# A change to a kernel

A Trainium2 kernel in raw Bass. Each change is traced through the code before it is run; then its result is given, and at the end why.

## The inputs

From the reference program:

~~~python
kernel_name = 'mk_xattn_seq_d1_seqx_r4_582dd6'
~~~

The reference program's inputs, by name, type and shape:

~~~text
x: float32 [8, 256, 1024]
ctx_4096: float32 [8, 256, 1024]
L0_xattn_Wq: float32 [1024, 1024]
L0_xattn_Aq: float32 [1024, 16]
L0_xattn_Bq: float32 [16, 1024]
L0_xattn_Wk: float32 [1024, 256]
L0_xattn_Ak: float32 [1024, 16]
L0_xattn_Bk: float32 [16, 256]
L0_xattn_Wv: float32 [1024, 256]
L0_xattn_Av: float32 [1024, 16]
L0_xattn_Bv: float32 [16, 256]
L0_xattn_Wo: float32 [1024, 1024]
L0_xattn_Ao: float32 [1024, 16]
L0_xattn_Bo: float32 [16, 1024]
~~~

## The kernel

This version passes the check below. Parts that the changes do not touch are left out, as marked.

~~~python
from contextlib import ExitStack
import concourse.bass as bass
from concourse import mybir
P = 128
NB = 8
S = 256
D = 1024
KT = D // P
HD = 32
NG = 8
GH = 4
KV = NG * HD
R = 4
LORA_SCALE = 2.0
SCORE_SCALE = float(HD) ** -0.5
SLOTS = 4 * NG
# ... lines 17 to 28 left out
DMA = 16
# ... lines 30 to 34 left out
PROLOGUE = [("k", 0, 0), ("k", 1, 0), ("q", 0, 0), ("v", 0, 0), ("q", 1, 0), ("q", 2, 0),
# ... lines 36 to 38 left out
BODY = [("q", 4, 0), ("q", 5, 0), ("q", 6, 0), ("q", 7, 0), ("k", 0, 1), ("k", 1, 1),
        ("q", 0, 1), ("q", 1, 1), ("q", 2, 1), ("q", 3, 1), ("v", 0, 1), ("v", 1, 1)]
LAST = [g for g in BODY if g[2] == 0]
PRO = len(PROLOGUE)
PER = len(BODY)
SPLITS_PER = sum(g[0] != "v" for g in BODY)
# ... lines 45 to 51 stand in the diff
OUT_SLOT = 18
OUT_STEPS = (2, 2, 5, 5, 5, 5, 5, 5, 5, 5, 4, 6, 6, 6, 6, 6, 6, 6, 6)
# ... lines 54 to 61 left out
WEAVE = (((),) + ((("v", 3),),) * 3 + ((("q", 3),),) * 3 + ((("q", 6),),)
         + ((("q", 9),), (("v", 9),), (("v", 6), ("n", 3)), (("n", 9),), (("n", 9),), (("n", 9),), (("n", 9),), (("n", 9),)))
# ... lines 64 to 70 stand in the diff
            return ctx.enter_context(nc.sbuf_tensor(name, shape, dt))
        def sem(name):
            return ctx.enter_context(nc.semaphore(name))
        w_hl = [sb("w_hi", [P, KT, D], F32R), sb("w_lo", [P, KT, D], F32R)]
        wkv_both = sb("wkv_both", [P, 2, KT, 2 * KV], F32R)
        x_both = sb("x_both", [P, 2, KT, S], F32R)
        c_both = sb("c_both", [P, 2, KT, S], F32R)
# ... lines 78 to 85 left out
        stage = sb("stage", [P, 2 * D], F32)
        lora_o_sb = sb("lora_o", [P, 2, D], F32R)
# ... lines 88 to 99 left out
        p1_copy = sb("p1_copy", [P, 512], F32)
        pt_flat = probs_t[:].rearrange("p a b c d -> p (a b c d)")
        w_raw = [pt_flat[:, 512 * i:512 * (i + 1)] for i in range(8)] + [
            stage[:, D + 512 * i:D + 512 * (i + 1)] for i in range(2)]
        w_raw_o = [stage[:, 512 * i:512 * (i + 1)] for i in range(4)] + [raw[:, i, :] for i in range(4)]
        def rows_of(tile, rows):
            return tile[0:rows].rearrange("p a b -> p (a b)")
        stack_a = [rows_of(q_stack[:, 0], KV_ROWS), rows_of(q_stack[:, 2], Q_ROWS)]
        stack_b = [rows_of(k_stack[:, 0:2], KV_ROWS), rows_of(q_stack[:, 3], Q_ROWS)]
        a_raw = [[rows_of(t, rows) for t in pair] for pair, rows in (((v_new, v_sb), KV_ROWS), ((ctx_stage, turned_sb), Q_ROWS))]
        b_raw = [rows_of(scales, KV_ROWS), stage[0:Q_ROWS, 0:D]]
        lora_o = [lora_o_sb[:, i, :] for i in range(2)]
# ... lines 112 to 117 left out
        wo_forms = {"B11": [t[:, 0:4, :] for t in wkv_hl], "B21": [t[:, 4:8, :] for t in wkv_hl],
                    "B12": [t[:, 0:4, 512:1024] for t in w_hl], "B22": [t[:, 4:8, 512:1024] for t in w_hl],
                    "T1": [t[:].rearrange("p (a b) n -> p a (b n)", b=2) for t in c_hl],
                    "T2": [t[:, 0:4, 512:1024] for t in w_hl],
                    "T3": [w_hl[1][:, 4 * i:4 * i + 4, 0:512] for i in range(2)],
# ... lines 123 to 129 stand in the diff
        u2, u3 = (t2_raw[:, i, :] for i in range(2))
        x_rows = [stage[:, D * i:D * (i + 1)] for i in range(2)]
        out_rows = [raw[:, 2 * i:2 * i + 2, :].rearrange("p a b -> p (a b)") for i in range(2)]
        banks = ctx.enter_context(nc.psum_tensor("banks", [P, 8, 512], F32))
        score_banks = [banks[:, i, :] for i in (0, 1, 5)]
        st_bank = [banks[:, 2 + i, :] for i in range(2)]
        ctx_bank = banks[:, 4, :]
        proj_bank = [banks[:, 6 + i, :] for i in range(2)]
# ... lines 138 to 147 stand in the diff
        k_stored = [sem(f"k_stored{i}") for i in range(2)]
        k_stacked = [sem(f"k_stacked{i}") for i in range(2)]
# ... lines 150 to 164 left out
        fold_mm = sem("fold_mm")
        w_summed = sem("w_summed")
# ... lines 167 to 172 stand in the diff
        x_ready = sem("x_ready")
        proj_mm = sem("proj_mm")
        proj_hi = sem("proj_hi")
        proj_part = sem("proj_part")
        proj_out = sem("proj_out")
# ... lines 178 to 193 left out
        ctx_done = sem("ctx_done")
# ... lines 195 to 207 left out
        o_mm = sem("o_mm")
        o_out = sem("o_out")
# ... lines 210 to 221 stand in the diff
            i = s % SLOTS
            return s - (2 if i < 2 else 5 if i == 2 else 3) + 1
        def split_number(i, n):
            return n * SPLITS_PER + (SPLITS_PRO + sum(g[0] != "v" for g in BODY[:i]))
# ... lines 226 to 242 stand in the diff
            return sum(not pe_adds(i) for i in range(f + 1))
        def adds_to(f):
            return sum(pe_adds(i) for i in range(f + 1))
        def sum_of(f):
            return w_sum[:, (sums_to(f) - 1) % SUM_RING, :]
        def lows_done(engine, f):
            engine.wait_ge(w_lo_dve, adds_to(f))
# ... lines 250 to 272 stand in the diff
            return banks[:, PRODUCTS[p][2], :]
        def products_to(v, p):
# ... lines 275 to 289 left out
        def need(engine, semaphore, value):
            if not isinstance(value, int) or value > 0:
                engine.wait_ge(semaphore, value)
        @block.sync
        def _(sp):
            def wait(semaphore, value):
                sp.wait_ge(semaphore, value)
                if not isinstance(value, int):
                    sp.sem_inc(sp_waits, 1)
            def load_inputs(src, b, j):
                sp.dma_start(raw[:, j, :], src[b, :, 2 * S * j:2 * S * (j + 1)]).then_inc(raw_in[j], DMA)
            def load_w(f):
                if f < FOLD_Q:
# ... lines 303 to 318 stand in the diff
                    wait(st_mm, st_before)
                for r, part in enumerate((0, 1, 0)):
                    sp.dma_start(q_stack[HD * r:HD * (r + 1), g % RING].bitcast(F32),
                                 q_dram[g % 4, part].rearrange("(c p) n -> p c n", c=GH)).then_inc(q_stacked[g % RING], DMA)
            def load_ctx(v, i):
                parts = ctx_dram[v].rearrange("(a h) p n -> h p a n", h=2)
                for h in range(2):
                    sp.dma_start(ctx_raw[i][:, :, S * h:S * (h + 1)], parts[h]).then_inc(ctx_in[i], DMA)
            def send_q(g, count):
                wait(proj_out, count)
                sp.dma_start(q_dram[g % 4].rearrange("h p n -> p h n"),
                             q_stage[:, g % 2].bitcast(F32)).then_inc(q_stored[g % 2], DMA)
            def send_k(m, count):
                wait(proj_out, count)
                sp.dma_start(k_dram[m].rearrange("h p n -> p h n"),
                             k_stage[:, m].bitcast(F32)).then_inc(k_stored[m], DMA)
            def stack_k(m, fills, st_before):
                wait(k_stored[m], fills * DMA)
                if not isinstance(st_before, int) or st_before > 0:
                    wait(st_mm, st_before)
                for r, part in enumerate((0, 0, 1)):
                    sp.dma_start(k_stack[HD * r:HD * (r + 1), 4 * m:4 * m + 4].bitcast(F32),
                                 k_dram[m, part].rearrange("(c p) n -> p c n", c=4)).then_inc(k_stacked[m], DMA)
            def load_stack(n, a, b):
                for i in range(2):
                    sp.dma_start(a_raw[n][i], a[:, 512 * i:512 * (i + 1)]).then_inc(lora_in[n], DMA)
                sp.dma_start(b_raw[n], b).then_inc(lora_in[n], DMA)
# ... lines 346 to 392 left out
            def body(b, first, last):
                unit0 = b * NG
                group0 = b * PER + PRO
                st0 = b * SLOTS
                fills = b * 4
                def place_of(g):
                    return (b, g) if g >= 0 else (b - 1, g + NG)
                def store_ctx(g):
                    wait(ctx_done, unit0 + (g + 1))
                    v, n = place_of(g)
                    rows = P // 2 * (n % 2)
                    sp.dma_start(ctx_dram[v, n - n % 2:n - n % 2 + 2, rows:rows + P // 2],
                                 ctx_stage[:, g % 2]).then_inc(ctx_stored[g % 2], DMA)
                def store_pair(g):
                    if first and g < 0:
                        return
                    wait(ctx_done, unit0 + (g + 2))
                    v, n = place_of(g)
                    for i in range(2):
                        sp.dma_start(ctx_dram[v, n + i], ctx_stage[:, i]).then_inc(ctx_stored[i], DMA)
                def load_x(*chunks):
                    for j in chunks:
                        wait(c_ready, b * 4 + (j + 5))
                        load_inputs(xt, b + 1, j)
                def put_rows(g):
                    wait(turned_out, unit0 + (g + 2))
                    rows = r_dram[g % 4]
                    if unit0 + g < PAIRED:
                        rows = rows.rearrange("(j h) n -> h j n", h=2)
                    sp.dma_start(rows, turned_sb[KM:KM + GH, (g + 1) % 2]).then_inc(r_stored[g % 2], DMA)
                def spread(g):
                    if first and g < 0:
                        return
                    wait(r_stored[g % 2], b * (4 * DMA) + DMA * (g // 2 + 1))
                    if unit0 + g < PAIRED:
                        need(sp, ctx_done, unit0 + (g - g % 2))
                        rows = P // 2 * (g % 2)
                        sp.dma_start(scales[rows:rows + P // 2].rearrange("p a n -> p (a n)"),
                                     r_dram[g % 4].rearrange("(j h) n -> j (h n)", h=2).unsqueeze(1).broadcast_to([2, HD, 2 * S])
                                     ).then_inc(r_spread[g % 2], DMA)
                        return
                    need(sp, ctx_done, unit0 + (g - 1))
                    sp.dma_start(scales[:, g % 2], r_dram[g % 4].unsqueeze(1).broadcast_to([GH, HD, S])
                                 ).then_inc(r_spread[g % 2], DMA)
                def send(i):
                    kind, g, _ = BODY[i] if not last else LAST[i]
                    if kind == "q":
                        send_q(g, group0 + (i + 1))
                    else:
# ... lines 442 to 529 stand in the diff
                put_rows(3)
# ... lines 531 to 536 stand in the diff
                put_rows(4)
                late_loads(12, 13)
                spread(4)
                late_loads(14)
                store_ctx(3)
                put_rows(5)
                late_loads(15)
                for i in range(2):
                    wait(ctx_stored[i], DMA * (1 + 3 * NG // 2))
# ... lines 546 to 558 left out
                for i in range(2):
                    wait(ctx_stored[i], DMA * (1 + 4 * NG // 2))
                wait(o_ready, 4)
                load_ctx(3, 1)
            def store_first(h):
                wait(o_out, 3 + h)
                sp.dma_start(out[0, P * h:P * (h + 1), :], x_rows[h]).then_inc(out_stored[h], DMA)
# ... lines 566 to 574 left out
            for h in range(2):
                wait(o_out, 7 + h)
                sp.dma_start(out[1, P * h:P * (h + 1), :], out_rows[h]).then_inc(out_stored[h], DMA)
                load_rows(2, h)
            def out_batch(v):
                if v + 2 < NB:
                    wait(form_lo, products_to(v, P4))
                    load_ctx(v + 2, v % 2)
                for h in range(2):
                    wait(o_out, 4 * v + 3 + h)
                    sp.dma_start(out[v, P * h:P * (h + 1), :], out_rows[h]).then_inc(out_stored[h], DMA)
# ... lines 586 to 588 left out
            for n, (h, half) in enumerate(((0, 0), (1, 1), (0, 1), (1, 0))):
                cols = slice(512 * half, 512 * (half + 1))
                wait(o_out, 4 * (NB - 1) + n + 1)
                sp.dma_start(out[NB - 1, P * h:P * (h + 1), cols], out_rows[h][:, cols]).then_inc(out_stored[h], DMA)
            for h in range(2):
                wait(out_stored[h], DMA * (NB + 2))
        @block.gpsimd
        def _(pool):
            for i, (tile, value) in enumerate(((ident, 1.0), (half_ident, 0.5))):
                nc.gpsimd.memset(tile[:], 0.0).then_inc(ident_zero, 1)
                pool.wait_ge(ident_zero, i + 1)
                nc.gpsimd.affine_select(out=tile[:], in_=tile[:], compare_op=ALU.not_equal, fill=value,
                                        base=0, pattern=[[-1, P]],
                                        channel_multiplier=1).then_inc(ident_ready, 1)
            def w_low(f):
# ... lines 604 to 609 stand in the diff
                pool.wait_ge(stack_hi_act, 2 * n + 1)
                nc.gpsimd.tensor_tensor(stack_b[n][b_rows], b_raw[n][b_rows], stack_b[n][b_rows],
                                        ALU.subtract).then_inc(stack_lo_pool, 1)
                pool.wait_ge(stack_lo_pool, 2 * n + 1)
                pool.wait_ge(stack_hi_act, 2 * n + 2)
                nc.gpsimd.tensor_tensor(stack_a[n][rows, 512:], a_raw[n][1][rows], stack_a[n][rows, 512:],
                                        ALU.subtract).then_inc(stack_lo_pool, 1)
# ... lines 617 to 633 left out
            pool.wait_ge(w_lo_pool, sums_to(FOLD_O - 1))
            def input_high(parts, j, fills, hi_done, hi_count):
                hi = parts[0][:, 2 * j:2 * j + 2, :].rearrange("p a b -> p (a b)")
                pool.wait_ge(raw_in[j], fills * DMA)
# ... lines 638 to 647 left out
            def build_stack_o(step):
# ... lines 649 to 651 left out
                if step < 3:
                    raw_part, part, i = ((o_b, b_dst, step), (o_b, b_dst, step), (o_a, a_dst, 0))[step]
                    cols = slice(512 * i, 512 * (i + 1))
                    nc.gpsimd.tensor_tensor(part[:, cols], raw_part[:, cols], ones[:, 0:1].broadcast_to([P, 2 * S]),
                                            ALU.mult).then_inc(lora_o_part, 1)
# ... lines 657 to 659 left out
                else:
                    kind, i = divmod(step - 3, 2)
                    rows = (slice(32, 64), slice(96, 128), slice(64, 128))[kind]
                    raw_part, part = (o_b, b_dst) if kind < 2 else (o_a, a_dst)
# ... lines 664 to 667 left out
            def place_max(b, u, hp):
# ... lines 669 to 671 left out
                nc.gpsimd.tensor_tensor(q_stack[rows, u % RING, heads],
                                        turned_sb[rows, u % 2].unsqueeze(1).broadcast_to([M_ROWS, 2, S]),
                                        head_mask[rows, heads].unsqueeze(2).broadcast_to([M_ROWS, 2, S]),
                                        ALU.mult).then_inc(max_placed, 1)
                pool.wait_ge(max_placed, b * (2 * NG) + (2 * u + hp + 1))
            def slot(b, s, first, last):
                u, c = divmod(s, 4)
                if s == 14 and not last:
                    pool.wait_ge(proj_mm, b * PER + (PRO + BODY.index(("q", 7, 0)) + 1))
                    next_high(b, 0)
                if c == TURN and u >= 0 and not (last and u >= NG):
# ... lines 683 to 691 stand in the diff
                        pool.wait_ge(proj_mm, b * PER + PRO)
                    input_split(c_hl, j, b * 2 + 3, c_hi_done, b * 4 + (j + 5), c_ready)
                if s == 5:
                    pool.wait_ge(proj_out, b * PER + PRO)
                    need(pool, ctx_mm, b * NG)
                    nc.gpsimd.tensor_tensor(v_sb[:], v_new[:], ones[:, 0:2].unsqueeze(2).broadcast_to([P, 2, KV]), ALU.mult).then_inc(v_moved, 1)
# ... lines 698 to 700 left out
                if first and s in LORA_O_SLOTS:
                    build_stack_o(LORA_O_SLOTS.index(s))
# ... lines 703 to 719 left out
            def add_rows(v):
                def add(i, l, what):
                    x = row_quarter(x_rows, i, l)
                    nc.gpsimd.tensor_tensor(x, x, what, ALU.add).then_inc(rows_added, 1)
# ... lines 724 to 739 left out
        def _(act):
            def high(parts, j, done, fills):
                act.wait_ge(raw_in[j], fills * DMA)
                nc.scalar.activation(parts[0][:, 2 * j:2 * j + 2, :].rearrange("p a b -> p (a b)"),
                                     raw[:, j, :], ACT.Copy).then_inc(done, 1)
            def w_high(f):
                if pe_adds(f):
                    act.wait_ge(fold_mm, f + 1)
                    nc.scalar.activation(w_piece(f, 0), fold_bank(f), ACT.Copy,
                                         scale=LORA_SCALE).then_inc(w_hi_done, 1)
# ... lines 750 to 755 stand in the diff
                    if stored is not None:
                        act.wait_ge(q_stored[i % 2], stored)
                    nc.scalar.activation(q_stage[:, i % 2, 0, :], proj_bank[bank][:, 0:S],
                                         ACT.Copy).then_inc(proj_hi, 1)
                else:
                    if stored is not None:
                        act.wait_ge(k_stored[i], stored)
                    nc.scalar.activation(k_stage[:, i, 0, :], proj_bank[bank][:, 0:S],
                                         ACT.Copy, scale=-SCORE_SCALE).then_inc(proj_hi, 1)
# ... lines 765 to 775 left out
            def exp_turned(b, u, j):
# ... lines 777 to 779 left out
                if j == 0:
                    need(act, ctx_mm, contexts_before(n))
                    if n == 1:
                        act.wait_ge(w_lo_pool, sums_to(FOLD_O - 1))
# ... lines 784 to 815 left out
            def proj_highs(b, s, last):
                for i, (kind, gi, nxt) in enumerate(LAST if last else BODY):
                    if end_slot(i, last) + 1 == s and kind != "v":
                        fills = b * 4 + (4 * nxt + gi // 2) if kind == "q" else b + 1
                        proj_high(kind, gi, i % 2, b * PER + (PRO + i), fills * DMA)
            def slot(b, s, first, last):
# ... lines 822 to 831 left out
                    proj_high("q", 3, EARLY % 2, EARLY, DMA)
# ... lines 833 to 841 stand in the diff
                        nc.scalar.activation(o_parts[1][0][:, 2 * j:2 * j + 2, :].rearrange("p a b -> p (a b)"),
                                             ctx_raw[1][:, j, :], ACT.Copy).then_inc(first_hi, 1)
            for s in range(-AHEAD, FIRST + SLOTS):
                slot(0, s, True, False)
            for b in range(1, NB - 1):
                for s in range(FIRST, FIRST + SLOTS):
                    slot(b, s, False, False)
            for s in range(FIRST, SLOTS + 4):
                slot(NB - 1, s, False, True)
            def t_high(name, raw_tile, steps):
                act.wait_ge(t_step, steps)
                nc.scalar.activation(wo_forms[name][0], raw_tile, ACT.Copy).then_inc(t_hi, 1)
            def form_high(v, p):
# ... lines 855 to 859 left out
                else:
                    act.wait_ge(form_added, 4 * (v - 2) + ADDED.index(name) + 1)
                nc.scalar.activation(form(p, 0), form_source(v, p), ACT.Copy).then_inc(form_hi, 1)
            def copy_first(v):
# ... lines 864 to 866 left out
                nc.scalar.activation(p1_copy[:], product_bank(P1), ACT.Copy).then_inc(copied, 1)
            act.wait_ge(st_mm, NB * SLOTS)
# ... lines 869 to 879 left out
            for i in range(2):
                act.wait_ge(q_stored[i], NB * 4 * DMA)
# ... lines 882 to 891 left out
        def _(dve):
            def build_stack(n):
                rows = slice(32, KV_ROWS - 32) if n == 0 else slice(32, 48)
                dve.wait_ge(lora_in[n], DMA * 3)
                nc.vector.tensor_copy(stack_a[n][:, 0:512], a_raw[n][0]).then_inc(stack_hi_dve, 1)
                dve.wait_ge(stack_hi_dve, n + 1)
                nc.vector.tensor_tensor(stack_a[n][rows, 0:512], a_raw[n][0][rows], stack_a[n][rows, 0:512],
                                        ALU.subtract).then_inc(stack_lo_dve, 1)
            def w_total(f):
                dve.wait_ge(fold_mm, f + 1)
                dve.wait_ge(*w_landed(f))
                if sums_to(f) > SUM_RING:
                    dve.wait_ge(w_lo_pool, sums_to(f) - SUM_RING)
# ... lines 905 to 914 stand in the diff
                    out=w_piece(f, 1), in0=fold_bank(f), scalar=LORA_SCALE, in1=w_piece(f, 0),
                    op0=ALU.mult, op1=ALU.subtract).then_inc(w_lo_dve, 1)
            def narrow_low(kind, i, bank, group_id, splits, moves):
                src = proj_bank[bank][:, 0:S]
                if kind == "v":
                    dve.wait_ge(proj_mm, group_id + 1)
                    need(dve, v_moved, moves)
                    nc.vector.tensor_copy(v_new[:, i, :], src).then_inc(proj_out, 1)
                elif kind == "k":
                    dve.wait_ge(proj_hi, splits)
                    nc.vector.scalar_tensor_tensor(
                        out=k_stage[:, i, 1, :], in0=src, scalar=-SCORE_SCALE, in1=k_stage[:, i, 0, :],
                        op0=ALU.mult, op1=ALU.subtract).then_inc(proj_out, 1)
                else:
                    dve.wait_ge(proj_hi, splits)
                    nc.vector.tensor_tensor(q_stage[:, i % 2, 1, :], src, q_stage[:, i % 2, 0, :],
                                            ALU.subtract).then_inc(proj_out, 1)
            def proj_low(kind, i, bank, group_id, splits, moves):
                main, minor = (proj_bank[bank][:, S * n:S * (n + 1)] for n in range(2))
                if kind == "v":
                    dve.wait_ge(proj_mm, group_id + 1)
# ... lines 936 to 938 left out
                    nc.vector.tensor_tensor(v_new[:, i, :], minor, v_new[:, i, :], ALU.add).then_inc(proj_out, 1)
# ... lines 940 to 1047 left out
            def first_rows(j):
                half, qh = divmod(j, 2)
                cols = slice(512 * half, 512 * (half + 1))
                dve.wait_ge(rows_in[qh], DMA)
                dve.wait_ge(o_mm, j + 1)
                nc.vector.tensor_tensor(x_rows[qh][:, cols], first_out_bank(j), x_rows[qh][:, cols],
                                        ALU.add).then_inc(o_out, 1)
            def first_low(j):
                hi, lo = (t[:, 2 * j:2 * j + 2, :].rearrange("p a b -> p (a b)") for t in o_parts[1])
                dve.wait_ge(first_hi, j + 1)
                nc.vector.tensor_tensor(lo, ctx_raw[1][:, j, :], hi, ALU.subtract).then_inc(o_ready, 1)
            def t1_piece(n):
# ... lines 1060 to 1066 stand in the diff
                    if kt == 0:
                        dve.wait_ge(ctx_mm, (NB - 1) * NG + 7)
                    dve.wait_ge(t_step, n - 3)
                    nc.vector.tensor_tensor(t1_raw[:, kt, :], t3_raw[:, kt, :],
                                            wo_forms["B11"][0][:, kt, :].bitcast(F32), ALU.subtract).then_inc(t_step, 1)
                else:
                    dve.wait_ge(t_step, n - 3)
                    nc.vector.tensor_tensor(t1_raw[:, kt, :], t1_raw[:, kt, :],
                                            wo_forms["B11"][1][:, kt, :].bitcast(F32), ALU.subtract).then_inc(t_step, 1)
# ... lines 1076 to 1080 left out
            def t_low(name, raw_tile, highs):
                dve.wait_ge(t_hi, highs)
                nc.vector.tensor_tensor(wo_forms[name][1], raw_tile, wo_forms[name][0], ALU.subtract).then_inc(t_lo, 1)
            def form_low(v, p):
                dve.wait_ge(form_hi, products_to(v, p))
                nc.vector.tensor_tensor(form(p, 1), form_source(v, p), form(p, 0), ALU.subtract).then_inc(form_lo, 1)
            def slot(b, s, first, last):
                u, c = divmod(s, 4)
                if last:
                    if s in OUT_ROWS:
                        first_rows(OUT_ROWS.index(s))
# ... lines 1092 to 1096 left out
                if c == 0 and here:
                    split_max(b, u)
# ... lines 1099 to 1108 stand in the diff
                    if b * NG + u - 2 >= PAIRED:
                        normalize(b, u - 2)
                    elif u % 2 and b * NG + u - 3 >= 0:
                        normalize_pair(b, u - 3)
                if last:
                    if s - 1 in FIRST_SPLIT:
                        first_low(FIRST_SPLIT.index(s - 1))
# ... lines 1116 to 1138 left out
            def plain_rows(n):
                half, h = 1 - n // 2, n % 2
# ... lines 1141 to 1187 left out
            for i in range(2):
                dve.wait_ge(ctx_stored[i], DMA * (1 + NB * NG // 2))
# ... lines 1190 to 1207 left out
            for v in range(2, NB):
                for p in range(7):
                    take_product(v, p)
                    if v + 1 < NB:
                        form_low(v + 1, p)
# ... lines 1213 to 1224 stand in the diff
                if pe_adds(f):
                    pe.wait_ge(*w_landed(f))
                if f < FOLD_Q:
# ... lines 1228 to 1239 stand in the diff
                if kind == "q":
                    still, moving = w_hl[w_part][:, kt, P * i:P * (i + 1)], x_hl[t_part][:, kt, :]
                elif kind == "k":
                    still, moving = wkv_hl[w_part][:, kt, P * i:P * (i + 1)], c_hl[t_part][:, kt, :]
                else:
                    still, moving = c_hl[t_part][:, kt, P * i:P * (i + 1)], wkv_hl[w_part][:, kt, KV:2 * KV]
                mm = nc.tensor.matmul(proj_bank[bank][:, 0:S], still, moving, start=(k == 0), stop=(k == GROUP_MM - 1))
                if k == GROUP_MM - 1:
                    mm.then_inc(proj_mm, 1)
            def group_step(kind, i, bank, k):
                kt, piece = divmod(k, 3)
# ... lines 1251 to 1253 left out
                part = int(piece == narrow)
# ... lines 1255 to 1266 left out
                if k == GROUP_MM - 1:
                    mm.then_inc(proj_mm, 1)
# ... lines 1269 to 1296 left out
            def context(b, u):
# ... lines 1298 to 1301 left out
                for t in range(2):
                    for h in range(GH):
                        last = nc.tensor.matmul(
                            ctx_bank[HD * h:HD * (h + 1), 0:S],
                            v_sb[:, t, HD * (u % NG):HD * (u % NG + 1)],
                            p_buf(b * NG + u)[:, t, h, :], start=(t == 0), stop=(t == 1),
                            tile_position=(0, HD * h))
# ... lines 1309 to 1314 stand in the diff
                for t in range(2):
                    for k in range(4):
                        g, j = u + k // 2, k % 2
                        last = nc.tensor.matmul(
                            ctx_bank[HD * k:HD * (k + 1), :].rearrange("p (h n) -> p h n", h=2),
# ... lines 1320 to 1323 left out
            def out_step(i, bank, qh, half, k):
                kt, product = divmod(k, 3)
# ... lines 1326 to 1343 left out
            def early_step(n):
                j, k = divmod(n, GROUP_MM)
                kind, i, _ = PROLOGUE[j]
                if k == 0 and j >= 2:
                    pe.wait_ge(proj_out, j - 1)
# ... lines 1349 to 1359 left out
            for n, pieces in enumerate(WEAVE):
                if n == 4:
                    pe.wait_ge(stack_lo_pool, 4)
                fold_mms(FOLD_Q + n)
                for group, steps in pieces:
                    for _ in range(steps):
                        early_step(starts[group])
                        starts[group] += 1
# ... lines 1368 to 1380 stand in the diff
                    lo = EARLY_FILL * (s + AHEAD)
                    groups, todo = PROLOGUE[EARLY:], range(lo, lo + EARLY_FILL)
                else:
                    fill = LAST_FILL if last else FILL
                    lo = fill * (s - FIRST)
                    groups, todo = LAST if last else BODY, range(lo, lo + fill)
                for k in todo:
                    j, step = divmod(k, GROUP_MM)
                    if j >= len(groups):
                        break
                    kind, i, nx = groups[j]
# ... lines 1392 to 1399 stand in the diff
                        inputs_ready(kind, i, step, b + 1)
                    (narrow_step if last or s < FIRST else group_step)(kind, i, j % 2, step)
                if c == 0:
                    if b * NG + u - 2 >= PAIRED:
                        context(b, u - 2)
                    elif u % 2 and b * NG + u - 3 >= 0:
# ... lines 1406 to 1408 left out
                if last:
                    for step in out_group(s):
                        j, k = divmod(step, GROUP_MM)
# ... lines 1412 to 1426 stand in the diff
            for b in range(1, NB - 1):
                for s in range(FIRST, FIRST + SLOTS):
                    slot(b, s, False, False)
            for s in range(FIRST, SLOTS + 5):
                slot(NB - 1, s, False, True)
            pe.wait_ge(o_ready, 4)
            for n in range(4):
                if n == 2:
                    pe.wait_ge(ctx_done, NB * NG)
                for k in range(GROUP_MM):
                    out_step(1, out_bank(n), n % 2, 1 - n // 2, k)
            def product(v, p):
# ... lines 1439 to 1442 left out
                if v == 2 and p in (P1, P7):
                    pe.wait_ge(o_out, 4 if p == P1 else 8)
# ... lines 1445 to 1449 left out
                for k in range(12):
                    kt, part = divmod(k, 3)
# ... lines 1452 to 1508 left out
~~~

## The check

Each version is built for the chip and then run in the instruction-level simulator with its race detector on. The run must end, and the outputs must be finite and agree with the reference within bounds. A version can fail by a data race, a semaphore race, a deadlock, NaN or inf, wrong values, a read of memory that it has not written, or a refusal by the build. The simulator fills memory that was never written with NaN and refuses most reads of bytes that still belong to an earlier tile.

## Change 1, to the kernel above

~~~diff
--- before.py
+++ after.py
@@ -45,7 +45,9 @@
 SPLITS_PRO = sum(g[0] != "v" for g in PROLOGUE)
 assert PER * GROUP_MM == SLOTS * FILL
 FOLD_KV, FOLD_Q, FOLD_O = 0, KT, 3 * KT
-FOLDS = 5 * KT
+WO_TILES = 2 * KT
+FOLD_AT, FOLD_PACE = 9, 8
+FOLD_BATCHES = 4
 WARM_UP = 32
 FOLD_SLOTS = (4, 5, 8, 9, 12, 13, 16, 17) + tuple(range(20, 28))
 LAST_FILL = 6
@@ -64,7 +66,7 @@
 W_RING = 10
 KV_ROWS, Q_ROWS = 96, 80
 SUM_RING = 4
-PAIRED = NB * NG - NG - 2
+PAIRED = NB * NG - NG
 def xattn(nc, xt, ct, xn, wq, wkv, wo, akv, bkv, aq, bq, a4o, b4o, out):
     with ExitStack() as ctx:
         def sb(name, shape, dt):
@@ -123,7 +125,7 @@
                     "T4": [t[:].rearrange("p (a b) n -> p a (b n)", b=2) for t in x_hl]}
         t3_raw = w_sum
         t1_raw, t2_raw = (probs_t[:, i].rearrange("p a b n -> p (a b n)").rearrange("p (a n) -> p a n", a=4)
-                          for i in (1, 0))
+                          for i in range(2))
         p_room = [probs_t[:, 0], probs_t[:, 1],
                   w_sum[:].rearrange("p a b -> p (a b)").rearrange("p (t h n) -> p t h n", t=2, h=GH)]
         t4_raw = t1_raw
@@ -138,10 +140,11 @@
         q_dram = nc.dram_tensor("q_parts", [4, 2, P, S], F32, kind="Internal").ap()
         k_dram = nc.dram_tensor("k_parts", [2, 2, P, S], F32, kind="Internal").ap()
         r_dram = nc.dram_tensor("r_rows", [4, GH, S], F32, kind="Internal").ap()
+        wo_dram = nc.dram_tensor("wo_sums", [WO_TILES, P, 512], F32, kind="Internal").ap()
         ctx_dram = nc.dram_tensor("context", [NB, NG, P, S], F32, kind="Internal").ap()
         raw_in = [sem(f"raw_in{i}") for i in range(4)]
         w_in = [sem(f"w_in{i}") for i in range(W_RING)]
-        wo_in = [sem(f"wo_in{i}") for i in range(4)]
+        wo_in = [sem(f"wo_in{i}") for i in range(8)]
         lora_in = [sem(f"lora_in{i}") for i in range(3)]
         q_stored = [sem(f"q_stored{i}") for i in range(2)]
         q_stacked = [sem(f"q_stacked{i}") for i in range(RING)]
@@ -167,6 +170,13 @@
         w_hi_done = sem("w_hi_done")
         w_lo_dve = sem("w_lo_dve")
         w_lo_pool = sem("w_lo_pool")
+        wo_raw_in = sem("wo_raw_in")
+        wo_folded = sem("wo_folded")
+        wo_summed = sem("wo_summed")
+        wo_kept = sem("wo_kept")
+        wo_hi_dve = sem("wo_hi_dve")
+        wo_hi_act = sem("wo_hi_act")
+        wo_lo = sem("wo_lo")
         c_hi_done = sem("c_hi_done")
         c_ready = sem("c_ready")
         x_hi_done = sem("x_hi_done")
@@ -210,12 +220,10 @@
         block = ctx.enter_context(nc.Block())
         def p_buf(n):
             if n >= PAIRED:
-                return p_room[(n + 1) % 2]
+                return p_room[n % 2]
             return p_room[(n + 1) % 3]
         def contexts_before(n):
-            if n >= PAIRED:
-                return n - 1
-            return n - 1 if n % 2 else n - 2
+            return n - 1 if n % 2 or n > PAIRED else n - 2
         def score_bank(s):
             return score_banks[s % SLOTS % 30 % 3]
         def bank_freed(s):
@@ -226,17 +234,26 @@
         def end_slot(i, last=False):
             return FIRST + (GROUP_MM * (i + 1) - 1) // (LAST_FILL if last else FILL)
         def fold_tile(f):
-            base = FOLD_Q if f < FOLD_O else FOLD_O
-            return (f - base) % KT, (f - base) // KT
+            return (f - FOLD_Q) % KT, (f - FOLD_Q) // KT
         def w_raw_of(f):
-            return w_raw[f % W_RING] if f < FOLD_O else w_raw_o[f % 4 + 4 * (f >= FOLD_O + KT)]
+            return w_raw[f % W_RING]
+        def wo_home(n):
+            return n % 4 + 4 * (n >= KT)
+        def wo_landed(n):
+            return wo_in[wo_home(n)], DMA * (n % KT // 4 + 1)
+        def wo_split(n, part):
+            kt, half = n % KT, n // KT
+            return wo_piece(part, kt, half)
+        def fold_of(b, s):
+            k, off = divmod(s - FOLD_AT, FOLD_PACE)
+            if 1 <= b <= FOLD_BATCHES and s >= FOLD_AT and off == 0:
+                return 4 * (b - 1) + k
+            return None
         def lora_o_ready(engine):
             engine.wait_ge(lora_ready, 2)
             engine.wait_ge(lora_b_ready, 4)
         def w_landed(f):
-            if f < FOLD_O:
-                return w_in[f % W_RING], DMA * (f // W_RING + 1)
-            return wo_in[f % 4], DMA * ((f - FOLD_O) // 4 + 1)
+            return w_in[f % W_RING], DMA * (f // W_RING + 1)
         def pe_adds(f):
             return f < FOLD_Q or f in (FOLD_Q + 1, FOLD_Q + 3, FOLD_Q + 5, FOLD_Q + 7, FOLD_Q + 8, FOLD_Q + 12)
         def sums_to(f):
@@ -250,23 +267,21 @@
             if sums_to(f):
                 engine.wait_ge(w_lo_pool, sums_to(f))
         def fold_bank(f):
-            return banks[:, f % 4, :] if f < FOLD_O else proj_bank[f - FOLD_O not in (2, 3, 6, 7)]
+            return banks[:, f % 4, :]
         def w_piece(f, part):
             if f < FOLD_Q:
                 return wkv_hl[part][:, f, :]
             kt, half = fold_tile(f)
-            if f >= FOLD_O:
-                return wo_piece(part, kt, half)
             return w_hl[part][:, kt, 512 * half:512 * (half + 1)]
         def wo_piece(part, kt, half):
             return w_hl[part][:, kt, 512:1024] if half else wkv_hl[part][:, kt, :]
-        def fold_chunks(s):
-            return [FOLD_O + FOLD_SLOTS.index(s)] if s in FOLD_SLOTS else []
+        def split_tiles(s):
+            return [FOLD_SLOTS.index(s)] if s in FOLD_SLOTS else []
         def out_group(s):
             i = s - OUT_SLOT
             return range(sum(OUT_STEPS[:i]), sum(OUT_STEPS[:i + 1])) if 0 <= i < len(OUT_STEPS) else ()
         def first_out_bank(j):
-            return proj_bank[j == 2]
+            return proj_bank[j % 2]
         def out_bank(n):
             return banks[:, 2 + n, :]
         def product_bank(p):
@@ -303,16 +318,28 @@
                     src = wkv[f]
                 else:
                     kt, half = fold_tile(f)
-                    src = (wq if f < FOLD_O else wo)[kt, :, 512 * half:512 * (half + 1)]
-                before = f - (W_RING if f < FOLD_O else 4)
-                if before >= (0 if f < FOLD_O else FOLD_O):
+                    src = wq[kt, :, 512 * half:512 * (half + 1)]
+                before = f - W_RING
+                if before >= 0:
                     if pe_adds(before):
                         wait(fold_mm, before + 1)
-                    elif FOLD_O <= before < FOLD_O + KT:
-                        wait(w_hi_done, before + 1)
                     else:
                         wait(w_summed, sums_to(before))
                 sp.dma_start(w_raw_of(f), src).then_inc(w_landed(f)[0], DMA)
+            def fetch_raw(n):
+                if 0 <= n < WO_TILES:
+                    need(sp, wo_kept, DMA * n)
+                    kt, half = n % KT, n // KT
+                    sp.dma_start(p1_copy[:], wo[kt, :, 512 * half:512 * (half + 1)]).then_inc(wo_raw_in, DMA)
+            def keep_sum(n):
+                if 0 <= n < WO_TILES:
+                    wait(wo_summed, n + 1)
+                    sp.dma_start(wo_dram[n], p1_copy[:]).then_inc(wo_kept, DMA)
+            def load_sum(n):
+                wait(wo_kept, DMA * (n + 1))
+                if n % KT >= 4:
+                    wait(wo_lo, n - 3)
+                sp.dma_start(w_raw_o[wo_home(n)], wo_dram[n]).then_inc(wo_landed(n)[0], DMA)
             def stack_q(g, fills_of_stage, st_before):
                 wait(q_stored[g % 2], fills_of_stage * DMA)
                 if not isinstance(st_before, int) or st_before > 0:
@@ -442,88 +469,96 @@
                         send_k(g, group0 + (i + 1))
                 pos = {g: i for i, g in enumerate(LAST if last else BODY)}
                 if last:
-                    last_body(b, fills, st0, put_rows, spread, store_ctx, lambda g: send(pos["q", g, 0]))
+                    last_body(b, fills, st0, put_rows, spread, store_ctx, store_pair, lambda g: send(pos["q", g, 0]))
                     return
-                spread(-1)
+                tile = 4 * (b - 1)
                 stack_q(3, fills + 2, st0)
                 stack_k(1, b + 1, st0)
                 put_rows(0)
+                spread(-1)
+                keep_sum(tile - 1)
                 load_x(0)
                 send(pos["q", 4, 0])
+                fetch_raw(tile)
+                stack_q(4, fills + 3, st0 + 4)
+                put_rows(1)
+                spread(0)
                 store_pair(-2)
-                stack_q(4, fills + 3, st0 + 4)
-                spread(0)
-                put_rows(1)
                 load_x(1)
                 send(pos["q", 5, 0])
                 load_x(2)
-                spread(1)
                 send(pos["q", 6, 0])
                 stack_q(5, fills + 3, st0 + 8)
                 put_rows(2)
+                spread(1)
+                keep_sum(tile)
                 load_x(3)
                 send(pos["q", 7, 0])
+                fetch_raw(tile + 1)
+                stack_q(6, fills + 4, st0 + 12)
+                put_rows(3)
+                spread(2)
                 store_pair(0)
-                stack_q(6, fills + 4, st0 + 12)
-                spread(2)
                 load_context(b + 2, 0)
-                put_rows(3)
                 load_context(b + 2, 1)
+                send(pos["k", 0, 1])
                 load_context(b + 2, 2)
-                send(pos["k", 0, 1])
-                spread(3)
                 load_context(b + 2, 3)
                 send(pos["k", 1, 1])
                 stack_q(7, fills + 4, st0 + 16)
                 put_rows(4)
+                spread(3)
                 stack_k(0, b + 2, st0 + 16)
+                keep_sum(tile + 1)
                 send(pos["q", 0, 1])
+                fetch_raw(tile + 2)
+                stack_q(0, fills + 5, st0 + 20)
+                put_rows(5)
+                spread(4)
                 store_pair(2)
-                stack_q(0, fills + 5, st0 + 20)
-                spread(4)
-                put_rows(5)
                 send(pos["q", 1, 1])
-                spread(5)
                 send(pos["q", 2, 1])
                 stack_q(1, fills + 5, st0 + 24)
                 put_rows(6)
+                spread(5)
+                keep_sum(tile + 2)
                 send(pos["q", 3, 1])
+                fetch_raw(tile + 3)
                 stack_q(2, fills + 6, st0 + 28)
+                put_rows(7)
+                spread(6)
                 store_pair(4)
-                spread(6)
-                put_rows(7)
                 if b == NB - 2:
-                    lora_o_ready(sp)
-                    for f in range(FOLD_O, FOLD_O + 4):
-                        load_w(f)
-            def last_body(b, fills, st0, put_rows, spread, store_ctx, send):
+                    for n in range(4):
+                        load_sum(n)
+            def last_body(b, fills, st0, put_rows, spread, store_ctx, store_pair, send):
                 def late_loads(*chunks):
                     for i in chunks:
-                        load_w(FOLD_O + i)
+                        load_sum(i)
                 def first_loads(*chunks):
                     for j in chunks:
                         wait(c_ready, b * 4 + (j + 5))
-                        load_w(FOLD_O + KT + j)
-                spread(-1)
-                store_ctx(-2)
+                        load_sum(KT + j)
                 stack_q(3, fills + 2, st0)
                 stack_k(1, b + 1, st0)
                 put_rows(0)
+                spread(-1)
                 late_loads(4, 5)
-                store_ctx(-1)
                 send(4)
-                spread(0)
                 stack_q(4, fills + 3, st0 + 4)
                 put_rows(1)
+                spread(0)
+                store_pair(-2)
                 late_loads(6, 7)
                 send(5)
+                stack_q(5, fills + 3, st0 + 8)
+                put_rows(2)
                 spread(1)
                 store_ctx(0)
-                stack_q(5, fills + 3, st0 + 8)
-                put_rows(2)
                 first_loads(0, 1)
                 spread(2)
                 send(6)
+                wait(wo_lo, 6)
                 load_rows(0, 0)
                 store_ctx(1)
                 stack_q(6, fills + 4, st0 + 12)
@@ -531,6 +566,7 @@
                 first_loads(2, 3)
                 spread(3)
                 send(7)
+                wait(wo_lo, KT)
                 load_rows(0, 1)
                 store_ctx(2)
                 stack_q(7, fills + 4, st0 + 16)
@@ -604,6 +640,13 @@
                 pool.wait_ge(w_hi_done, f + 1)
                 nc.gpsimd.tensor_tensor(w_piece(f, 1), sum_of(f), w_piece(f, 0),
                                         ALU.subtract).then_inc(w_lo_pool, 1)
+            def wo_low(n):
+                if n < KT:
+                    pool.wait_ge(wo_hi_dve, n + 1)
+                else:
+                    pool.wait_ge(wo_hi_act, n - KT + 1)
+                nc.gpsimd.tensor_tensor(wo_split(n, 1), w_raw_o[wo_home(n)], wo_split(n, 0),
+                                        ALU.subtract).then_inc(wo_lo, 1)
             def stack_lows(n):
                 rows = slice(32, KV_ROWS - 32) if n == 0 else slice(32, 48)
                 b_rows = slice(64, KV_ROWS) if n == 0 else slice(64, Q_ROWS)
@@ -683,9 +726,9 @@
                     for hp in range(2):
                         place_max(b, u, hp)
                 if last:
-                    for f in fold_chunks(s - 1):
-                        w_low(f)
-                        pool.wait_ge(w_lo_pool, sums_to(f))
+                    for n in split_tiles(s - 1):
+                        wo_low(n)
+                        pool.wait_ge(wo_lo, n + 1)
                 if s in SPLIT_SLOTS[last]:
                     j = SPLIT_SLOTS[last].index(s)
                     if j == 0:
@@ -750,6 +793,10 @@
                 else:
                     act.wait_ge(w_summed, sums_to(f))
                     nc.scalar.activation(w_piece(f, 0), sum_of(f), ACT.Copy).then_inc(w_hi_done, 1)
+            def wo_high(n):
+                act.wait_ge(proj_mm, (NB - 1) * PER + PRO + len(LAST))
+                act.wait_ge(*wo_landed(n))
+                nc.scalar.activation(wo_split(n, 0), w_raw_o[wo_home(n)], ACT.Copy).then_inc(wo_hi_act, 1)
             def proj_high(kind, i, bank, group_id, stored):
                 act.wait_ge(proj_mm, group_id + 1)
                 if kind == "q":
@@ -833,9 +880,9 @@
                 if first and s == 6:
                     build_stack_o()
                 if last:
-                    for f in fold_chunks(s):
-                        if f >= FOLD_O + KT:
-                            w_high(f)
+                    for n in split_tiles(s):
+                        if n >= KT:
+                            wo_high(n)
                     if s in FIRST_SPLIT:
                         j = FIRST_SPLIT.index(s)
                         act.wait_ge(ctx_in[1], 2 * DMA)
@@ -905,10 +952,16 @@
                 nc.vector.scalar_tensor_tensor(
                     out=sum_of(f), in0=fold_bank(f), scalar=LORA_SCALE, in1=w_raw_of(f),
                     op0=ALU.mult, op1=ALU.add).then_inc(w_summed, 1)
-            def wo_high(f):
+            def wo_total(n):
+                dve.wait_ge(wo_folded, n + 1)
+                dve.wait_ge(wo_raw_in, DMA * (n + 1))
                 nc.vector.scalar_tensor_tensor(
-                    out=w_piece(f, 0), in0=fold_bank(f), scalar=LORA_SCALE, in1=w_raw_of(f),
-                    op0=ALU.mult, op1=ALU.add).then_inc(w_hi_done, 1)
+                    out=p1_copy[:], in0=ctx_bank, scalar=LORA_SCALE, in1=p1_copy[:],
+                    op0=ALU.mult, op1=ALU.add).then_inc(wo_summed, 1)
+            def wo_high(n):
+                dve.wait_ge(proj_mm, (NB - 1) * PER + PRO)
+                dve.wait_ge(*wo_landed(n))
+                nc.vector.tensor_copy(wo_split(n, 0), w_raw_o[wo_home(n)]).then_inc(wo_hi_dve, 1)
             def w_low(f):
                 dve.wait_ge(w_hi_done, f + 1)
                 nc.vector.scalar_tensor_tensor(
@@ -1060,7 +1113,7 @@
                 op, kt = divmod(n, 4)
                 if op == 0:
                     if kt == 0:
-                        dve.wait_ge(w_lo_pool, sums_to(FOLDS - 1))
+                        dve.wait_ge(wo_lo, WO_TILES)
                     nc.vector.tensor_tensor(t3_raw[:, kt, :], wo_forms["B12"][0][:, kt, :].bitcast(F32),
                                             wo_forms["B12"][1][:, kt, :].bitcast(F32), ALU.add).then_inc(t_step, 1)
                 elif op == 1:
@@ -1099,10 +1152,12 @@
                 if c == 0 and u >= 0 and not (last and u > NG):
                     turn_max(b, u)
                 if last:
-                    for f in fold_chunks(s):
-                        w_total(f)
-                        if f < FOLD_O + KT:
-                            wo_high(f)
+                    for n in split_tiles(s):
+                        if n < KT:
+                            wo_high(n)
+                tile = fold_of(b, s - 1)
+                if tile is not None:
+                    wo_total(tile)
                 if c == 3 and here:
                     reciprocal(b, u)
                 if c == 3:
@@ -1213,12 +1268,10 @@
         @block.tensor
         def _(pe):
             def fold_mms(f):
-                before = f - (4 if f < FOLD_O else 1)
-                if before >= (0 if f < FOLD_O else FOLD_O):
+                before = f - 4
+                if before >= 0:
                     if pe_adds(before):
                         pe.wait_ge(w_lo_dve, adds_to(before))
-                    elif FOLD_O <= before < FOLD_O + KT:
-                        pe.wait_ge(w_hi_done, before + 1)
                     else:
                         pe.wait_ge(w_summed, sums_to(before))
                 bank = fold_bank(f)
@@ -1228,12 +1281,19 @@
                     a, b = stack_a[0][:, P * f:P * (f + 1)], stack_b[0]
                 else:
                     kt, half = fold_tile(f)
-                    a, b = (stack_a[1], stack_b[1]) if f < FOLD_O else lora_o
+                    a, b = stack_a[1], stack_b[1]
                     a, b = a[:, P * kt:P * (kt + 1)], b[:, 512 * half:512 * (half + 1)]
                 if pe_adds(f):
                     nc.tensor.matmul(bank, half_ident[:], w_raw_of(f), start=True, stop=False)
                 last = nc.tensor.matmul(bank, a, b, start=not pe_adds(f), stop=True)
                 last.then_inc(fold_mm, 1)
+            def wo_fold(b, s, n):
+                if n == 0:
+                    lora_o_ready(pe)
+                pe.wait_ge(ctx_done, b * NG + s // 4 - 2)
+                kt, half = n % KT, n // KT
+                nc.tensor.matmul(ctx_bank, lora_o[0][:, P * kt:P * (kt + 1)], lora_o[1][:, 512 * half:512 * (half + 1)],
+                                 start=True, stop=True).then_inc(wo_folded, 1)
             def narrow_step(kind, i, bank, k):
                 kt, product = divmod(k, 3)
                 w_part, t_part = ((0, 0), (0, 1), (1, 0))[product]
@@ -1309,6 +1369,7 @@
                 last.then_inc(ctx_mm, 1)
             def context_pair(b, u):
                 need(pe, ctx_done, b * NG + u)
+                need(pe, wo_summed, min(WO_TILES, 4 * (b - 1) + u // 2 + 1))
                 pe.wait_ge(st_exp, b * SLOTS + (4 * u + 8))
                 if u == 0:
                     pe.wait_ge(v_moved, b + 1)
@@ -1368,13 +1429,9 @@
             pe.wait_ge(consts_ready, 4)
             def slot(b, s, first, last):
                 u, c = divmod(s, 4)
-                if last:
-                    for f in fold_chunks(s):
-                        if f == FOLD_O:
-                            lora_o_ready(pe)
-                        if f - FOLD_O in (0, 2, 4, 6, 8):
-                            pe.wait_ge(proj_out, b * PER + (PRO + (f - FOLD_O) // 2))
-                        fold_mms(f)
+                tile = fold_of(b, s)
+                if tile is not None:
+                    wo_fold(b, s, tile)
                 if not (first and u < 1) and not (last and u > NG):
                     scores_t(b, u - 1, c)
                 if s < FIRST:
@@ -1392,8 +1449,6 @@
                     if step == 0:
                         pe.wait_ge(proj_out, EARLY + j - 1 if s < FIRST else
                                    b * PER + (PRO + j - 1))
-                        if last and j >= 1:
-                            pe.wait_ge(w_hi_done, FOLD_O + 2 * j)
                     if first and s >= FIRST and k == 0:
                         lows_done(pe, FOLD_O - 1)
                     if nx:
@@ -1412,15 +1467,12 @@
                         half, qh = divmod(j, 2)
                         if step == 0:
                             pe.wait_ge(c_ready, 4 * NB + 4)
-                            pe.wait_ge(w_hi_done, FOLD_O + KT)
-                        if k == 0 and j == 1:
-                            pe.wait_ge(o_out, 1)
-                        if k == 0 and j == 2:
-                            pe.wait_ge(w_summed, sums_to(FOLDS - 1))
-                        if k == 0 and j == 3:
-                            pe.wait_ge(o_out, 2)
+                        if k == 0 and j < 2:
+                            pe.wait_ge(proj_out, b * PER + PRO + 3 + j)
+                        if k == 0 and j >= 2:
+                            pe.wait_ge(o_out, j - 1)
                         if qh == 0 and k % 3 == 0:
-                            lows_done(pe, FOLD_O + KT * half + k // 3)
+                            pe.wait_ge(wo_lo, KT * half + k // 3 + 1)
                         out_step(0, first_out_bank(j), qh, half, k)
             for s in range(-AHEAD, FIRST + SLOTS):
                 slot(0, s, True, False)
~~~

### Trace

1. Hunks in diff order.
   - Constants: `FOLDS` goes; `WO_TILES` = 16, `FOLD_AT` 9, `FOLD_PACE` 8, `FOLD_BATCHES` 4. `PAIRED` goes from 54 to 56.
   - `t1_raw`/`t2_raw` swap halves of `probs_t`; `p_buf` changes parity and `contexts_before` its boundary at `PAIRED`.
   - New DRAM `wo_dram`, eight `wo_in`, seven new semaphores.
   - Helpers `wo_home`, `wo_landed`, `wo_split`, `fold_of`. `first_out_bank` becomes `proj_bank[j % 2]`.
   - SP: `fetch_raw`, `keep_sum`, `load_sum`; both bodies are reordered.
   - Pool, ACT, DVE: `wo_low`, `wo_high`, `wo_total`. PE: `wo_fold` into `ctx_bank`, with changed waits in `context_pair` and the out groups.

2. Fold slots. `fold_of` gives s = 9, 17, 25, 33 for b = 1..4, so n = 4(b-1)+k runs 0..15. DVE uses `fold_of(b, s - 1)`, at s = 10, 18, 26, 34. Does slot 34 exist in a batch? The visible ranges are `range(FIRST, FIRST + SLOTS)`, so it needs FIRST >= 3. FIRST's line is left out. Pool's `s == 14` wait for q7, whose end is FIRST + 95//9 = FIRST+10, fits FIRST = 3 (end 13). The `s == 5` move needs `ctx_mm` b*NG, met by the pair at slot 4, so FIRST <= 4. The printed lines are consistent with 3 but do not prove it; FIRST = 2 would lose tile 3 of each batch and hang.

3. `ctx_bank` sharing. `wo_fold` waits `ctx_done` >= b*NG + s//4 - 2, giving b*NG + 0, 2, 4, 6. Pairs are issued at s = 4 (u = -2), 12 (0), 20 (2), 28 (4) and normalised by DVE at 7, 15, 23, 31. Each wait thus names exactly the pair before it, and DVE reaches it before its own wait for the fold at 10, 18, 26, 34. No cycle there.
   In return `context_pair` waits `wo_summed` min(16, 4(b-1)+u//2+1): b=1 gives 1, 2, 3 for u = 0, 2, 4; at b=2, u=-2 it is 4 + (-1) + 1 = 4. For b=0 the values are -3, -2, -1, and for b=1, u=-2 it is 0; `need` skips them all. At b=5, u=-2 it is 16. The bank is therefore never written by PE while DVE reads it, which the Trainium skill's PSUM page says would raise a collision.

4. `p1_copy`. Fetch n waits `wo_kept` DMA*n, `wo_total` waits `wo_raw_in` DMA*(n+1), and keep n waits `wo_summed` n+1. Only one DMA of each kind is in flight, so counting on a single semaphore is sound; the skill's DMA page warns only about several in flight. `wo_total` has one PSUM and one SBUF input and writes the same F32 elements it reads: legal. The operands `lora_o` are ordered by `lora_o_ready(pe)` at n == 0.

5. Can SP stall DVE for ever? For b=1 SP runs `put_rows(0)` (turn near slot 4), `spread(-1)`, `load_x(0)`, `send` q4 (end 5), then `fetch_raw(0)`: before DVE slot 10. `keep_sum(0)` follows `put_rows(2)` (slot 12), so its event at 10 precedes. Fetch 1 follows q7 (end 13) and is needed at 18. Keep 1 (18) follows `put_rows(4)` (20). Fetch 2 follows q0 of the next batch (end 21) and is needed at 26. Fetch 3 follows q3 (end 29) and is needed at 34. Keep 3 is in b=2 as `keep_sum(tile - 1)`. At b=5 `keep_sum(15)` is in range and the fetches are not; at b=0 all are negative. No cycle in the printed order.

6. Moved spreads and stores. `spread(2)` needs `ctx_done` unit0+2, whose pair needs spreads 0 and 1, both earlier. `store_pair(0)` likewise. `r_dram` has four rows: `put_rows(4)` overwrites row 0 after `store_pair(0)` has waited for the normalisation that consumed it; `put_rows(2)` and `put_rows(3)` follow `store_pair(-2)`. Row reuse is ordered.

7. The pairing boundary. Unit 55 is now paired, 56 single. `spread(0)` in the last body writes `scales[:, 0]` on all partitions after waiting `ctx_done` only to unit0-1 = 55, and now stands before `store_pair(-2)`, which would wait 56. Could it overwrite rows still read by `normalize_pair(54)`? By the `ctx_done` wait alone, that depends on whether the pair adds 2 in one increment. Its line is left out. Every printed wait inside the paired part is even (`unit0 + (g - g % 2)`, `b * NG + u`), and the pair fills one [128, 512] bank, so one instruction adding 2 is the natural reading; then 55 is met only by 56. In the earlier code `store_pair(4)` covered the like place, so by the `ctx_done` wait alone this remains a residual risk; `put_rows(1)`, just before `spread(0)`, also waits `turned_out` unit0+3, which DVE raises at slot 8, after the pair at slot 7.

8. Probability buffers. n=54 takes room 1, 55 room 2, 56 room 0, 57 room 1. n=56 waits `ctx_mm` 54, freeing room 0 from unit 53. n=57 waits 56, freeing room 1 from 54. n=58 waits 57. The pair runs at slot 4 and scores of 57 at slot 8, so no deadlock. Unit 62 ends in room 0 and 63 in room 1; `t1_raw` is now room 0 and its wait is `ctx_mm` 63: the swap matches. `t3_raw` (room 2) is written after `wo_lo` 16, with unit 55's context long consumed.

9. Last-batch splits. Homes 0..3 are in `stage`, 4..7 in `raw`. `load_sum(4)` waits `wo_lo` 1, `load_sum(12)` waits 9: the previous user of each home. `wo_landed` reads 16, then 32 on that home. `wo_high` for n < 8 writes `wkv_hl` after `proj_mm` 7*PER+PRO, all earlier k and v groups; for n >= 8 it writes columns 512.. of `w_hl` after the four LAST groups. Both hold. `load_rows(0, 0)` covers homes 0 and 1, last used by tile 5: `wait(wo_lo, 6)`. `load_rows(0, 1)` covers tiles 6 and 7: `wait(wo_lo, KT)`.
   Tile 5 splits at 13, Pool at 14, with `send(6)` ahead of that wait; late loads 12 and 13 wait for Pool at 21 and 22, before ACT at 24 and 25. No stall loop.

10. Out groups. j=0 uses bank 0 after `proj_out` +3 (group 2), j=1 bank 1 after +4 (group 3), j=2 waits `o_out` 1, j=3 waits 2. The step sums put j=1 at slot 24, j=2 at 29, j=3 at 33. `wo_lo` KT*half + kt + 1 covers high and low, since Pool waited for the high; qh=1 follows in PE order. The removed `w_hi_done` waits protected folds in `proj_bank` that no longer exist. `FOLDS` has no printed use left.

11. Weighing. Nothing printed fails. Two places rest on unseen lines: FIRST, and, by the `ctx_done` wait alone, the increment of `normalize_pair`. The riskiest new access is `wo_fold` writing `ctx_bank` between pairs, closed by `pe.wait_ge(ctx_done, b * NG + s // 4 - 2)` and the `wo_summed` wait in `context_pair`. The forecast is a pass, with a race at `spread(0)` or a hang at slot 34 as the alternatives.

Verdict before the run: it passes the check (chance of passing: 79 in 100).

### Result

The version passed the check. It also gave the right result on a Trainium2 chip.

## Why change 1 passed

A near version failed with a data race:

~~~text
RaceCondition: Single-core race (core 0)
WRITE(stage) without proper synchronization with prior op READ(stage) which is Pool instruction #262, but this WRITE is only synchronized with Pool instructions through #256. The current op is SDMA packets on HWDGE queue of SP (qSPDynamicHW) engines 0,1,2,3,4,5,6,7,8,9,10,11,12,13,14,15 (#630 on engine 0).
Prior Instruction I-2077 :  PL TensorTensor wait:S[wo_hi_dve]>=6 out=[dt.float32r@wkv_both_set+6656:[[8192, 128], [1, 512]]] in=[dt.float32@stage_set+512:[[2048, 128], [1, 512]], dt.float32r@wkv_both_set+2560:[[8192, 128], [1, 512]]] op=AluOpType.subtract  update:S[wo_lo]++1
[cut]
~~~

From that version to this one:

~~~diff
--- before.py
+++ after.py
@@ -559,4 +559,5 @@
                 spread(2)
                 send(6)
+                wait(wo_lo, 6)
                 load_rows(0, 0)
                 store_ctx(1)
@@ -566,4 +567,5 @@
                 spread(3)
                 send(7)
+                wait(wo_lo, KT)
                 load_rows(0, 1)
                 store_ctx(2)
~~~

The easiest place to break is the end of `stage`'s service as home for the split tiles. `wo_home` puts tiles 4 to 7 in homes 0 to 3, which are `stage` columns 0 to 2047 in pieces of 512. `load_rows` then brings the x rows into the same bytes: `x_rows[0]` covers homes 0 and 1, `x_rows[1]` homes 2 and 3.

Pool's `wo_low` is the last reader of each home. `load_sum` waits `wo_lo` n - 3 only where `n % KT >= 4`, so before `load_rows(0, 0)` SP has waited on it for at most 4, by tile 7. `load_sum(8)` and `load_sum(9)` add no `wo_lo` wait. Tiles 4 and 5 need 5 and 6, which `wait(wo_lo, 6)` supplies; `wait(wo_lo, KT)` supplies 8 for tiles 6 and 7.

The near version lacks exactly these two lines. Its message names I-2077, waiting `wo_hi_dve` >= 6, so tile 5, reading `stage_set+512`, home 1, against an SP DMA write. That write is likely `load_rows(0, 0)`; the message does not print its range. The second wait guards the same pattern; its removal alone was not run.

The deciding rule comes from the code's buffer aliasing and from the message: SP's order with other DMAs does not order its write after Pool's read.

The trace in hindsight. Step 9 decided it: homes 0 and 1, "last used by tile 5: `wait(wo_lo, 6)`", the pair the near version raced on. Step 11 nevertheless ranked `wo_fold` as the riskiest access, not this one.

Step 2 rested on `FIRST`, whose line is left out; its "so FIRST <= 4" is a weak inference from the slot 5 wait, not a proof. Step 7 guessed that `normalize_pair` adds 2 in one increment, its line being unseen.

The passing run ends, so the hang feared at slot 34 is absent, and no race was reported at `spread(0)`. It does not print either left-out line. `load_rows`' own lines are also left out.

To carry over. When a change stages new tiles in a buffer that a later DMA reuses, take the last reader of each piece and check that the DMA's queue has waited for that reader's full count, not the smaller count that earlier reloads needed.
